# A change to a kernel

A Trainium2 kernel in raw Bass. Each change is traced through the code before it is run; then its result is given, and at the end why.

## The inputs

From the reference program:

~~~python
kernel_name = 'mk_conv_seq_d4_conv_nchw128_r2_a26876'
~~~

The reference program's inputs, by name, type and shape:

~~~text
x: float32 [4, 64, 32, 32]
L0_conv_w1: float32 [64, 64]
L0_conv_b1: float32 [64]
L0_conv_w2: float32 [64, 64]
L0_conv_b2: float32 [64]
L0_conv_w3: float32 [64, 64]
L0_conv_b3: float32 [64]
L0_conv_wd1: float32 [64, 64]
L0_conv_bd1: float32 [64]
L0_conv_wd2: float32 [64, 64]
L0_conv_bd2: float32 [64]
L0_conv_alpha: float32 []
L1_conv_w1: float32 [64, 64, 3, 3]
L1_conv_alpha1: float32 [1]
L1_conv_gamma1: float32 [64]
L1_conv_beta1: float32 [64]
L1_conv_w2: float32 [64, 64, 3, 3]
L1_conv_alpha2: float32 [1]
L1_conv_gamma2: float32 [64]
L1_conv_beta2: float32 [64]
L2_conv_w1: float32 [64, 64, 3, 3]
L2_conv_w2: float32 [64, 64, 3, 3]
L2_conv_gamma1: float32 [64]
L2_conv_beta1: float32 [64]
L2_conv_mean1: float32 [64]
L2_conv_var1: float32 [64]
L2_conv_gamma2: float32 [64]
L2_conv_beta2: float32 [64]
L2_conv_mean2: float32 [64]
L2_conv_var2: float32 [64]
L3_conv_w1: float32 [16, 64]
L3_conv_g1: float32 [16]
L3_conv_b1: float32 [16]
L3_conv_x_min: float32 [16, 4]
L3_conv_x_max: float32 [16, 4]
L3_conv_y_min: float32 [16, 4]
L3_conv_y_max: float32 [16, 4]
L3_conv_g2: float32 [64]
L3_conv_b2: float32 [64]
~~~

## The kernel

This version passes the check below. Parts that the changes do not touch are left out, as marked.

~~~python
from contextlib import ExitStack
import concourse.bass as bass
from concourse import mybir
F32 = mybir.dt.float32
BF16 = mybir.dt.bfloat16
F32R = mybir.dt.float32r
ALU = mybir.AluOpType
ACT = mybir.ActivationFunctionType
AX = mybir.AxisListType
NB, C, H, W = 4, 64, 32, 32
S2 = W // 2
HW = H * W
HALF = H * S2
JT = HW // 128
PITCH = S2 + 1
PAD = 1 + (H + 2) * PITCH + 1
OC, BOX = 16, 4
EPS = 1e-5
MAGIC = 12582912.0
QN, QP = -4.0, 3.0
LEVELS = 15.0
PIECES = 8
LSQ_G = float((C * C * 9 * QP) ** -0.5)
(P_B1, P_B2, P_B3, P_BD1, P_BD2, P_ALPHA, P_LA, P_L1G, P_L1B, P_L2G, P_L2B, P_L2M, P_L2V, P_G1, P_BT1,
 P_G2, P_BT2, P_XMAX, P_XMIN, P_YMAX, P_YMIN, P_W1) = (
    0, 1, 2, 3, 4, 5, 6, 8, 10, 12, 14, 16, 18, 20, 21, 22, 38, 54, 118, 182, 246, 310)
P_COLS = 326
K_ID, K_AVG2, K_AVG8, K_AVGQ, K_IR, K_IR1, K_JW, K_JW1, K_MASK = 0, 128, 256, 384, 512, 544, 576, 608, 640
K_COLS = 644
HEAD = 6
WA_COLS = 640 + HEAD
NA, NBW = 384, 192
WARM = 7
RELU_DVE = (0, 8)
D_AFTER = 3
H_BANK, HT_BANK, AVG_BANK = 6, 4, 5
BANKS = ((6, 4, 5, 0), (7, 1, 2, 3))
def c_after(b):
    return 5
def b_after(b):
    return 1 if b == 0 else 0
def attention_uses():
    uses = [("C", 0), ("B", 0)]
    for b in range(NB):
        for t in range(JT):
            uses.append(("S", b * JT + t))
            if b == 0 and t == 1:
                uses.append(("D", 0))
            if b + 1 < NB and t in (b_after(b), c_after(b), D_AFTER):
                uses.append(({b_after(b): "B", c_after(b): "C", D_AFTER: "D"}[t], b + 1))
    return uses
def build(nc, x, wa, wconv, par, cst, out):
    uses = attention_uses()
    by_act, by_dve = [], []
# ... lines 55 to 59 left out
    with ExitStack() as ctx:
        def sb(name, shape, dt=F32):
            return ctx.enter_context(nc.sbuf_tensor(name, [128] + shape, dt))
        def sem(name):
            return ctx.enter_context(nc.semaphore(name))
        def sems(name, n):
            return [sem(f"{name}{i}") for i in range(n)]
        parm = sb("parm", [P_COLS])
        consts = sb("consts", [K_COLS])
# ... lines 69 to 99 left out
        hmv = sb("hmv", [2])
        h_dev, h_v, h_ve_t, h_recip, h_rstd, h_gain, h_mg = (sb(n, [1]) for n in (
            "h_dev", "h_v", "h_ve_t", "h_recip", "h_rstd", "h_gain", "h_mg"))
        h_a = sb("h_a", [1])
        h_b = sb("h_b", [1])
        st2 = sb("st2", [OC, 6])
        f_mean, f_v, f_recip, f_rstd, f_mg, f_mgr = (sb(n, [OC]) for n in (
            "f_mean", "f_v", "f_recip", "f_rstd", "f_mg", "f_mgr"))
        f_dev = sb("f_dev", [OC, 2])
        f_sq = sb("f_sq", [OC, 2])
        f_a = sb("f_a", [OC])
        f_b = sb("f_b", [OC])
        att = ExitStack()
        def sa(name, shape, dt=F32):
            return att.enter_context(nc.sbuf_tensor(name, [128] + shape, dt))
# ... lines 115 to 138 left out
        hs = sb("hs", [HALF])
        hblk = sb("hblk", [OC, 128])
        edge_buf = [rows_w[:].rearrange("q o n -> q (o n)")] + [box_t[:, i, :] for i in range(3)]
        xf, fo, ts = (box_t[:, i, :].rearrange("q (o n) -> q o n", o=OC) for i in range(3))
        ps = ctx.enter_context(nc.psum_tensor("ps", [128, 8, 512], F32))
        def slot(u):
            n = slot_of[u]
            return ps[:, 2 * n:2 * n + 2, :].rearrange("q a n -> q (a n)")
        y_of = (y1, y2, y3)
        def image(part, b, kh=1, ds=0, q=slice(0, 128)):
            first = 1 + PITCH * kh + ds
            return img[q, part, b, first:first + H * PITCH].rearrange("q (r s) -> q r s", s=PITCH)[:, :, 0:S2]
        def head(p):
            return wbc[:, 256 + p:257 + p]
        def as_rows(t):
            return t.rearrange("q (r s) -> q r s", s=S2)
        x_in = sems("x_in", NB)
        par_in, wa_in, cst_in, wconv_in = (sem(n) for n in ("par_in", "wa_in", "cst_in", "wconv_in"))
# ... lines 157 to 166 left out
        wq_zero, borders_zero, hblk_zero = (sem(n) for n in ("wq_zero", "borders_zero", "hblk_zero"))
# ... lines 168 to 175 left out
        x15_ready, xi_ready = sem("x15_ready"), sem("xi_ready")
        h_raw, h_mv, h_avg, h_var, h_vavg, h_ve, h_sqrt, h_ab, h_ready = (sem(n) for n in (
            "h_raw", "h_mv", "h_avg", "h_var", "h_vavg", "h_ve", "h_sqrt", "h_ab", "h_ready"))
        tr_ready, hblk_act, hblk_dve = sem("tr_ready"), sem("hblk_act"), sem("hblk_dve")
        t_ready, ts_act, f_ready = sem("t_ready"), sem("ts_act"), sem("f_ready")
        xt_ready, xf_ready = sem("xt_ready"), sem("xf_ready")
        f_stat, f_avg, f_sqr, f_vavg, f_ve, f_sqrt, f_bias, f_scale, f_add, f_out = (sem(n) for n in (
            "f_stat", "f_avg", "f_sqr", "f_vavg", "f_ve", "f_sqrt", "f_bias", "f_scale", "f_add", "f_out"))
        chain = sem("dve_chain")
        pchain = sem("pool_chain")
        stored, f_out_dve = sem("stored"), sem("f_out_dve")
        warm = spin[:]
        block = ctx.enter_context(nc.Block())
        @block.sync
        def _(sp):
            sp.dma_start(xd[:, 0, :], x[:, 0:HALF]).then_inc(x_in[0], 16)
            sp.wait_ge(wa_in, 16)
            sp.dma_start(wdd[:], wa[:, 256 + HEAD:WA_COLS]).then_inc(wdd_in, 16)
            sp.dma_start(parm[:], par).then_inc(par_in, 16)
            sp.dma_start(xd[:, 1, :], x[:, HALF:2 * HALF]).then_inc(x_in[1], 16)
            sp.dma_start(consts[:], cst).then_inc(cst_in, 16)
            for b in range(2, NB):
                sp.dma_start(xd[:, b, :], x[:, b * HALF:(b + 1) * HALF]).then_inc(x_in[b], 16)
            sp.dma_start(wraw[:].rearrange("q k n -> q (k n)"), wconv).then_inc(wconv_in, 16)
            for g in range(4):
                by_dve_relu = sum(o < 4 * (g + 1) for o in RELU_DVE)
                sp.wait_ge(f_out, 4 * (g + 1) - by_dve_relu)
                sp.wait_ge(f_out_dve, by_dve_relu)
                sp.dma_start(out[:, 512 * g:512 * (g + 1)],
                             fo[:, 4 * g:4 * g + 4, :].rearrange("q o n -> q (o n)")).then_inc(stored, 16)
            sp.wait_ge(stored, 64)
        @block.tensor
        def _(pe):
            mm = nc.tensor.matmul
            pe.wait_ge(warm_zero, 1)
            def keep_warm(n):
                for _ in range(n):
                    mm(ps[:, 6, :], warm[:, 0:128], warm, start=True, stop=True)
            keep_warm(WARM)
            def wait_slot(n):
                if n >= 3:
                    if uses[n - 3][0] == "D":
                        pe.wait_ge(d_done, by_dve[n - 3])
                    else:
                        pe.wait_ge(act_step, by_act[n - 3])
                        if n == 4:
                            pe.wait_ge(b_first, 2)
            def project(n, kind, b):
# ... lines 224 to 226 left out
                if kind == "C":
                    if b >= 2:
                        pe.wait_ge(gen[0], b - 1)
                    for p in range(2):
# ... lines 231 to 233 left out
                        last = mm(o[across, 0:HALF], wbc[q, 128 + 64 * p:192 + 64 * p], xd[q, b, :],
                                  start=True, stop=True)
                    last.then_inc(bc_ready, 1)
                    return
                if kind == "D" and b == 0:
# ... lines 239 to 271 left out
            def values(g):
                b, t = divmod(g, JT)
                y = ps[:, 6 + b % 2, :]
                if g == 0:
                    mm(y, wds[:], xd[:, b, :], start=True, stop=False)
                pe.wait_ge(dz_ready, g + 1)
                for p in range(2):
                    last = mm(y[64 * p:64 * p + 64, :], dz[:, g % 4, :], probs[:, g % 3, 512 * p:512 * p + 512],
                              start=False, stop=t == JT - 1)
                last.then_inc(pv_done, 1)
# ... lines 282 to 294 left out
            def arrived(k, b, part):
                if k == 3:
                    pe.wait_ge(q_ready, b + 1)
                else:
                    pe.wait_ge((hi_done, lo_done)[part], NB * k + b + 1)
            def main_taps(k, b, part, begin=True):
                arrived(k, b, part)
                for kh in range(3):
                    mm(ps[:, BANKS[k % 2][b], :], wq[:, k, kh, :], image(part, b, kh),
                       start=begin and part == kh == 0, stop=False)
# ... lines 305 to 319 left out
            def swap_images():
                swaps[0] += 2
                pe.wait_ge(sides_done, swaps[0])
            def convolve(k, b, begin=True):
                main_taps(k, b, 0, begin)
                main_taps(k, b, 1, begin)
            def convolve_rest(k):
                side_taps(k, 0, 1)
                convolve(k, 2)
                swap_images()
                side_taps(k, 1, 0, stop=True)
                arrived(k, 3, 0)
                arrived(k, 3, 1)
                side_taps(k, 2, 3, begin=True)
                convolve(k, 3, begin=False)
                swap_images()
                side_taps(k, 3, 2, stop=True)
            def keep_busy(n, bank):
                for _ in range(n):
                    mm(ps[:, bank, :], ident_bf[:], spin[:], start=True, stop=True)
            def average(k):
                spare = BANKS[1 - k][3]
                keep_busy(4, spare)
                pe.wait_ge(bn_mv[k], 1)
                mm(ps[:, BANKS[1 - k][0], 0:2], consts[:, K_AVG2:K_AVG2 + 128], mv[:, k, :],
                   start=True, stop=True).then_inc(bn_avg[k], 1)
                keep_busy((9, 15)[k], spare)
# ... lines 347 to 375 left out
            def residual(b, s):
                col = xi[:, b, :].rearrange("q (r s) -> q r s", s=S2)[:, :, s]
                pick = ident_bf[:].rearrange("q (p o x) -> q p o x", p=2, x=BOX)
                for x_ in range(BOX):
                    last = mm(ps[32 * x_:32 * x_ + 32, BANKS[1][b], 32 * s:32 * s + 32], col, pick[:, :, :, x_],
                              start=True, stop=True)
                return last
            def bottleneck(b):
                pe.wait_ge(xi_ready, b + 1)
                for i in range(3):
                    last = mm(ps[32 * b:32 * b + 32, H_BANK, :], wp[:, i, :], xi[:, b, :], start=i == 0, stop=i == 2)
                return last
            def residuals(b, h):
                for s in range(8 * h, 8 * h + 8):
                    last = residual(b, s)
                last.then_inc(xt_ready, 1)
            bottleneck(0)
            main_taps(3, 2, 0)
# ... lines 394 to 405 left out
            pe.wait_ge(h_mv, 1)
            mm(ps[:, AVG_BANK, 0:2], consts[:, K_AVG8:K_AVG8 + 128], hmv[:], start=True, stop=True).then_inc(h_avg, 1)
            keep_busy(3, BANKS[0][3])
            pe.wait_ge(h_var, 1)
            mm(ps[:, HT_BANK, 0:1], consts[:, K_AVG8:K_AVG8 + 128], h_v[:], start=True, stop=True).then_inc(h_vavg, 1)
            residuals(2, 0)
            residuals(2, 1)
            keep_busy(3, BANKS[0][3])
            pe.wait_ge(h_ready, 1)
            for sq in range(4):
                cols = slice(128 * sq, 128 * sq + 128)
                last = mm(ps[:, HT_BANK, cols], hs[:, cols], consts[:, K_ID:K_ID + 128], start=True, stop=True)
            last.then_inc(tr_ready, 1)
            residuals(3, 0)
            residuals(3, 1)
            keep_busy(2, BANKS[0][3])
            pe.wait_ge(hblk_act, 2)
            pe.wait_ge(hblk_dve, 2)
            pe.wait_ge(rows_ready, PIECES)
            pe.wait_ge(cols_placed, NB)
            def box_rows(g):
                pe.wait_ge(xf_ready, g + 1)
                for o in range(4 * g, 4 * g + 4):
                    last = mm(ps[:, BANKS[1][g], 128 * (o % 4):128 * (o % 4) + 128], hblk[:, o, :], rows_w[:, o, :],
                              start=True, stop=True)
                last.then_inc(t_ready, 1)
            def box_columns(g):
                pe.wait_ge(ts_act, g + 1)
                for o in range(4 * g, 4 * g + 4):
                    for x_ in range(BOX):
                        last = mm(ps[32 * x_:32 * x_ + 32, BANKS[0][g], 128 * (o % 4):128 * (o % 4) + 128],
                                  ts[:, o, 32 * x_:32 * x_ + 32],
                                  cols_blk[:, BOX * o + x_].rearrange("q b j -> q (b j)"), start=True, stop=True)
                last.then_inc(f_ready, 1)
            box_rows(0)
            box_rows(1)
            box_columns(0)
            box_rows(2)
            box_columns(1)
            box_rows(3)
            box_columns(2)
            box_columns(3)
            pe.wait_ge(f_stat, 1)
            avg, means, variances = consts[:, K_AVGQ:K_AVGQ + 128], ps[:, BANKS[1][0], 0:OC], ps[:, BANKS[1][1], 0:OC]
            mm(means, avg, st2[:, :, 1], start=True, stop=False)
            mm(means, avg, st2[:, :, 4], start=False, stop=True).then_inc(f_avg, 1)
            mm(variances, avg, st2[:, :, 2], start=True, stop=False)
            mm(variances, avg, st2[:, :, 5], start=False, stop=False)
            pe.wait_ge(f_sqr, 1)
            mm(variances, avg, f_sq[:, :, 0], start=False, stop=False)
            mm(variances, avg, f_sq[:, :, 1], start=False, stop=True).then_inc(f_vavg, 1)
        @block.scalar
        def _(act):
            act.dma_start(wbc[:], wa[:, 0:256 + HEAD]).then_inc(wa_in, 16)
            def run(o, i, f, **kw):
                return nc.scalar.activation(o, i, f, **kw)
            def b_out(b):
                act.wait_ge(bc_ready, 2 * b + 1)
                run(b32[:, b % 2, :], slot(("B", b)), ACT.Identity, bias=head(P_B1)).then_inc(act_step, 1)
            def c_out(b):
                act.wait_ge(bc_ready, 2 * b + 2)
                run(c32[:, b % 2, :], slot(("C", b))[:, 0:HALF], ACT.Identity, bias=nb2[:], scale=-1.0)\
                    .then_inc(act_step, 1)
            def exponentials(g):
                act.wait_ge(max_ready, g + 1)
                if g >= 3:
                    act.wait_ge(pv_done, g - 2)
                run(probs[:, g % 3, :], slot(("S", g)), ACT.Exp, bias=nmax[:, g:g + 1], scale=-1.0,
                    accum_out=zsum[:, g:g + 1]).then_inc(act_step, 1)
            def image_out(k, b, src, func, **kw):
                run(image(0, b), as_rows(src), func, **kw).then_inc(hi_done, 1)
                run(y_of[k][:, b, :], src, func, **kw).then_inc(gen[k], 1)
            def block0_out(b):
                act.wait_ge(pv_done, JT * (b + 1))
                image_out(0, b, ps[:, 6 + b % 2, :], ACT.Identity, bias=bd[:])
# ... lines 481 to 483 left out
            act.wait_ge(bc_ready, 1)
            run(c32[:, 0, :], slot(("C", 0))[:, 0:HALF], ACT.Identity, bias=nb2[:], scale=-1.0).then_inc(act_step, 1)
            act.wait_ge(bc_ready, 2)
            run(b32[:, 0, HALF:HW], slot(("B", 0))[:, HALF:HW], ACT.Identity, bias=head(P_B1))\
# ... lines 488 to 520 left out
            def inner(b):
                act.wait_ge(conv_done[2], b + 1)
                if b < 2:
                    act.wait_ge(gen[2], b + 3)
                else:
                    act.wait_ge(q_ready, b - 1)
                run(tmp[:, b % 2, :], ps[:, BANKS[0][b], :], ACT.Relu, bias=ev_bias[:, 0:1], scale=ev_scale[:, 0:1])\
                    .then_inc(q_relu, 1)
            def outer_out(b):
                act.wait_ge(sum_ready, b + 1)
                image_out(2, b, tmp[:, b % 2, :], ACT.Relu, bias=bn_b[:, 1:2])
            def scaled(b):
                act.wait_ge(gen[2], b + 1)
                run(x15[:, b, :], y3[:, b, :], ACT.Identity, bias=ev_bias[:, 1:2], scale=LEVELS)\
                    .then_inc(x15_ready, 1)
# ... lines 536 to 547 left out
            def x_out(b):
                act.wait_ge(xt_ready, 2 * (b + 1))
                run(xf[:, :, 32 * b:32 * b + 32], ps[:, BANKS[1][b], :].rearrange("q (j o) -> q o j", o=OC), ACT.Copy,
                    scale=1.0 / LEVELS).then_inc(xf_ready, 1)
            def rows_out(g):
                act.wait_ge(t_ready, g + 1)
                run(ts[:, 4 * g:4 * g + 4, :].rearrange("q o n -> q (o n)"), ps[:, BANKS[1][g], :], ACT.Copy)\
                    .then_inc(ts_act, 1)
            act.wait_ge(rows_ready, PIECES)
            x_out(0)
            x_out(1)
            act.wait_ge(h_ve, 1)
            run(h_rstd[:], h_recip[:], ACT.Sqrt).then_inc(h_sqrt, 1)
            act.wait_ge(h_ab, 2)
            run(hs[:].rearrange("q (s r) -> q r s", r=H), ps[:, H_BANK, :].rearrange("q (r s) -> q r s", s=S2),
                ACT.Relu, bias=h_b[:], scale=h_a[:]).then_inc(h_ready, 1)
            x_out(2)
            act.wait_ge(hblk_zero, 1)
            act.wait_ge(tr_ready, 1)
            for q in range(2):
                rows = slice(32 * q, 32 * q + 32)
                run(hblk[rows, :, rows], ps[rows, HT_BANK, :].rearrange("q (m o) -> q o m", o=OC), ACT.Copy)\
                    .then_inc(hblk_act, 1)
            x_out(3)
            for g in range(4):
                rows_out(g)
            act.wait_ge(f_ve, 1)
            run(f_rstd[:], f_recip[:], ACT.Sqrt).then_inc(f_sqrt, 1)
            act.wait_ge(f_bias, 1)
            for o in range(OC):
                if o not in RELU_DVE:
                    act.wait_ge(f_add, o + 1)
                    run(fo[:, o, :], fo[:, o, :], ACT.Relu, bias=f_b[:, o:o + 1]).then_inc(f_out, 1)
        @block.vector
        def _(dve):
            V = nc.vector
            links = [0]
            def link(ins):
                links[0] += 1
                ins.then_inc(chain, 1)
                dve.wait_ge(chain, links[0])
# ... lines 589 to 594 left out
            dve.wait_ge(wa_in, 16)
            V.tensor_scalar(nb2[:], head(P_B2), -1.0, None, ALU.mult).then_inc(biases, 1)
            V.tensor_tensor(bd[:], head(P_BD1), head(P_BD2), ALU.add).then_inc(biases, 1)
            V.tensor_copy(b3b[:], head(P_B3).to_broadcast([128, 128])).then_inc(w_sum, 1)
            def first_half_of_b():
                dve.wait_ge(bc_ready, 2)
                for cols in (slice(0, 128), slice(128, HALF)):
                    V.tensor_scalar(b32[:, 0, cols], slot(("B", 0))[:, cols], head(P_B1), None, ALU.add)\
                        .then_inc(b_first, 1)
            def value_weights():
                dve.wait_ge(w_fold, 1)
                alpha = head(P_ALPHA)
                V.tensor_scalar(wval[:], ps[:, 7, 0:64], alpha, None, ALU.mult).then_inc(w_val, 1)
                link(V.tensor_scalar(brow[:], ps[:, 7, 64:128], alpha, None, ALU.mult))
            def d_out(b):
                dve.wait_ge(d_ready, b + 1)
                if b >= 2:
                    dve.wait_ge(dz_ready, JT * (b - 1))
                both = slot(("D", b)).rearrange("q (p n) -> q p n", p=2)[:, :, 0:256]
                V.tensor_tensor(d32[:, b % 2].rearrange("q (p t) c -> q p t c", p=2),
                                both.rearrange("q p (t c) -> q p t c", c=C),
                                brow[:].unsqueeze(1).unsqueeze(1).to_broadcast([128, 2, JT // 2, C]), ALU.add)\
                    .then_inc(d_done, 1)
            def normalise(g):
                b, t = divmod(g, JT)
                dve.wait_ge(act_step, act_after[("S", g)])
                V.reciprocal(rz[:, g:g + 1], zsum[:, g:g + 1]).then_inc(rz_ready, 1)
                dve.wait_ge(rz_ready, g + 1)
                if t == 0:
                    dve.wait_ge(d_done, b + 1)
                if g >= 4:
                    dve.wait_ge(pv_done, g - 3)
                V.tensor_scalar(dz[:, g % 4, :], d32[:, b % 2, t, :], rz[:, g:g + 1], None, ALU.mult)\
                    .then_inc(dz_ready, 1)
            def low_part(k, b):
                dve.wait_ge(hi_done, NB * k + b + 1)
                dve.wait_ge(gen[k], b + 1)
                V.tensor_tensor(image(1, b), as_rows(y_of[k][:, b, :]), image(0, b).bitcast(F32), ALU.subtract)\
                    .then_inc(lo_done, 1)
            def place_b(k, src, nbw):
                for half in range(2):
                    q = slice(64 * half, 64 * half + 64)
                    o = slice(64 * (1 - half), 64 * (1 - half) + 64)
                    yield wq[q, k, 3:3 + nbw, o], src[q, NA:NA + 64 * nbw].rearrange("q (a n) -> q a n", n=64)
# ... lines 639 to 649 left out
            def lsq_clip(k):
                dve.wait_ge(wconv_in, 16)
                link(V.tensor_scalar(wtmp[:, k, :], wraw[:, k, :], lsq_r[:, k:k + 1], QP, ALU.mult, ALU.min))
            def lsq_round(k):
                w = wtmp[:, k, :]
                link(V.tensor_scalar(w, w, QN, MAGIC, ALU.max, ALU.add))
            def lsq_main(k):
                dve.wait_ge(wq_zero, 1)
                V.tensor_scalar(wq[:, k, 0:3, :], wtmp[:, k, 0:NA].rearrange("q (a n) -> q a n", n=128), MAGIC, None,
                                ALU.subtract).then_inc(wq_ready[k], 3)
            def lsq_side(k):
                for o, i in place_b(k, wtmp[:, k, :], 3):
                    V.tensor_scalar(o, i, MAGIC, None, ALU.subtract).then_inc(wq_ready[k], 1)
            def tanh_max(k):
                dve.wait_ge(tanh_done, k - 1)
                V.tensor_reduce(wmax[:, k - 2:k - 1], wraw[:, k, 0:NA], AX.X, ALU.max, apply_absolute_value=True)\
                    .then_inc(wmax_part, 1)
            def tanh_scale():
                dve.wait_ge(wmax_done, 1)
                link(V.tensor_scalar(wden[:], wmax_all[:], 2.0, None, ALU.mult))
                link(V.reciprocal(wden[:], wden[:]))
# ... lines 671 to 693 left out
                V.tensor_reduce(nmax[:, i:i + 1], slot(("S", i)), AX.X, ALU.min).then_inc(max_ready, 1)
# ... lines 695 to 739 left out
            def inner_normalisation():
                eg, eb, em = (parm[:, p:p + 2] for p in (P_L2G, P_L2B, P_L2M))
                dve.wait_ge(ev_sqrt, 1)
                link(V.tensor_tensor(ev_gain[:], ev_rstd[:], eg, ALU.mult))
                link(V.tensor_tensor(ev_shift[:], em, ev_gain[:], ALU.mult))
                link(V.tensor_tensor(ev_add[:], eb, ev_shift[:], ALU.subtract))
                link(V.tensor_scalar(ev_bias[:], ev_add[:], LEVELS, None, ALU.mult))
                link(V.tensor_scalar(ev_scale[:, 0:1], ev_gain[:, 0:1], 2.0, None, ALU.mult))
                V.tensor_scalar(ev_scale[:, 1:2], ev_gain[:, 1:2], 2.0 / LEVELS, None, ALU.mult).then_inc(ev_ready, 1)
                dve.wait_ge(ev_ready, 1)
            def link_stats(k, b):
                dve.wait_ge(conv_done[k], b + 1)
                link(V.bn_stats(st[:, k, b, :], ps[:, BANKS[k][b], :]))
# ... lines 753 to 766 left out
            def add_residual(b):
                if b >= 2:
                    dve.wait_ge(gen[2], b - 1)
                V.scalar_tensor_tensor(tmp[:, b % 2, :], ps[:, BANKS[1][b], :], bn_a[:, 1:2], y1[:, b, :],
                                       ALU.mult, ALU.add).then_inc(sum_ready, 1)
            def round_inner(b):
                v = tmp[:, b % 2, :]
                dve.wait_ge(q_relu, b + 1)
                V.tensor_scalar(q_in[:, b % 2, :], v, MAGIC, MAGIC, ALU.add, ALU.subtract).then_inc(q_int, 1)
                dve.wait_ge(q_int, b + 1)
                V.tensor_scalar(image(0, b), as_rows(q_in[:, b % 2, :]), LEVELS, None, ALU.min).then_inc(q_ready, 1)
            def outer(b):
                v = tmpo[:, b % 2, :]
                dve.wait_ge(conv_done[3], b + 1)
                dve.wait_ge(x15_ready, b + 1)
                link(V.scalar_tensor_tensor(v, ps[:, BANKS[1][b], :], ev_scale[:, 1:2], x15[:, b, :],
                                            ALU.mult, ALU.add))
                link(V.tensor_scalar(xi[:, b, :], v, MAGIC, MAGIC, ALU.add, ALU.subtract))
                V.tensor_scalar(xi[:, b, :], xi[:, b, :], 0.0, LEVELS, ALU.max, ALU.min).then_inc(xi_ready, 1)
            add_residual(0)
            add_residual(1)
# ... lines 788 to 806 left out
            link(V.tensor_tensor(h_dev[:], hmv[:, 0:1], ps[:, AVG_BANK, 0:1], ALU.subtract))
            V.scalar_tensor_tensor(h_v[:], h_dev[:], h_dev[:], hmv[:, 1:2], ALU.mult, ALU.add).then_inc(h_var, 1)
            link(V.tensor_scalar(h_gain[:], parm[:, P_G1:P_G1 + 1], 1.0 / LEVELS, None, ALU.mult))
            link(V.scalar_tensor_tensor(h_mg[:], ps[:, AVG_BANK, 0:1], -1.0, h_gain[:], ALU.mult, ALU.mult))
            dve.wait_ge(h_vavg, 1)
            link(V.tensor_scalar(h_ve_t[:], ps[:, HT_BANK, 0:1], LEVELS ** -2, EPS, ALU.mult, ALU.add))
            V.reciprocal(h_recip[:], h_ve_t[:]).then_inc(h_ve, 1)
            dve.wait_ge(h_sqrt, 1)
            V.tensor_tensor(h_a[:], h_rstd[:], h_gain[:], ALU.mult).then_inc(h_ab, 1)
            V.scalar_tensor_tensor(h_b[:], h_mg[:], h_rstd[:], parm[:, P_BT1:P_BT1 + 1], ALU.mult, ALU.add)\
                .then_inc(h_ab, 1)
            dve.wait_ge(hblk_zero, 1)
            dve.wait_ge(tr_ready, 1)
            for q in range(2, 4):
                rows = slice(32 * q, 32 * q + 32)
                V.tensor_copy(hblk[rows, :, rows], ps[rows, HT_BANK, :].rearrange("q (m o) -> q o m", o=OC))\
                    .then_inc(hblk_dve, 1)
            for o in range(OC):
                if o % 4 == 0:
                    dve.wait_ge(f_ready, o // 4 + 1)
                last = V.bn_stats(st2[:, o, :], ps[:, BANKS[0][o // 4], 128 * (o % 4):128 * (o % 4) + 128])
            last.then_inc(f_stat, 1)
            dve.wait_ge(f_avg, 1)
            dve.wait_ge(f_stat, 1)
            link(V.tensor_copy(f_mean[:], ps[:, BANKS[1][0], 0:OC]))
            link(V.tensor_tensor(f_dev[:], st2[:, :, 1:5:3], f_mean[:].unsqueeze(2).to_broadcast([128, OC, 2]),
                                 ALU.subtract))
            V.scalar_tensor_tensor(f_sq[:], f_dev[:], 64.0, f_dev[:], ALU.mult, ALU.mult).then_inc(f_sqr, 1)
            link(V.scalar_tensor_tensor(f_mg[:], f_mean[:], -1.0, parm[:, P_G2:P_G2 + OC], ALU.mult, ALU.mult))
            dve.wait_ge(f_vavg, 1)
            link(V.tensor_scalar(f_v[:], ps[:, BANKS[1][1], 0:OC], 1.0 / 64, EPS, ALU.mult, ALU.add))
            V.reciprocal(f_recip[:], f_v[:]).then_inc(f_ve, 1)
            dve.wait_ge(f_sqrt, 1)
            V.tensor_tensor(f_a[:], f_rstd[:], parm[:, P_G2:P_G2 + OC], ALU.mult).then_inc(f_scale, 1)
            V.tensor_tensor(f_mgr[:], f_mg[:], f_rstd[:], ALU.mult).then_inc(f_scale, 1)
            dve.wait_ge(f_scale, 2)
            dve.wait_ge(xf_ready, NB)
            for o in range(OC):
                V.scalar_tensor_tensor(fo[:, o, :], ps[:, BANKS[0][o // 4], 128 * (o % 4):128 * (o % 4) + 128],
                                       f_a[:, o:o + 1], xf[:, o, :], ALU.mult, ALU.add).then_inc(f_add, 1)
                if o == 0:
                    V.tensor_tensor(f_b[:], f_mgr[:], parm[:, P_BT2:P_BT2 + OC], ALU.add).then_inc(f_bias, 1)
                if o - 1 in RELU_DVE:
                    dve.wait_ge(f_bias, 1)
                    dve.wait_ge(f_add, o)
                    V.tensor_scalar(fo[:, o - 1, :], fo[:, o - 1, :], f_b[:, o - 1:o], 0.0, ALU.add, ALU.max)\
                        .then_inc(f_out_dve, 1)
        @block.gpsimd
        def _(pool):
            G = nc.gpsimd
            links = [0]
            def link(ins):
                links[0] += 1
                ins.then_inc(pchain, 1)
                pool.wait_ge(pchain, links[0])
            G.memset(wq[:].bitcast(F32), 0.0).then_inc(wq_zero, 1)
            pool.wait_ge(wq_zero, 1)
            pool.wait_ge(cst_in, 16)
            G.tensor_copy(ident_bf[:], consts[:, K_ID:K_ID + 128]).then_inc(id_ready, 1)
            pool.wait_ge(id_ready, 1)
            def pieces(t):
                n = C * W // PIECES
                return [t[:, n * p:n * (p + 1)] for p in range(PIECES)]
            def edge(i, offset, table):
                n = C // PIECES
                for p in range(PIECES):
                    G.tensor_tensor(edge_buf[i][:, n * W * p:n * W * (p + 1)].rearrange("q (k j) -> q k j", j=W),
                                    parm[:, offset + n * p:offset + n * (p + 1)].unsqueeze(2).to_broadcast([128, n, W]),
                                    consts[:, table:table + W].unsqueeze(1).to_broadcast([128, n, W]), ALU.add)\
                        .then_inc(edge_sum, 1)
                pool.wait_ge(edge_sum, PIECES * (i + 1))
                for v in pieces(edge_buf[i]):
                    G.tensor_scalar(v, v, 1.0, 0.0, ALU.min, ALU.max).then_inc(edge_clip, 1)
            pool.wait_ge(par_in, 16)
            w1 = parm[:, P_W1:P_W1 + OC]
            link(G.memset(wp[:], 0.0))
            link(G.tensor_copy(w1p[:, 0, :], w1))
            link(G.tensor_tensor(w1f[:], w1, w1p[:, 0, :], ALU.subtract))
            link(G.tensor_copy(w1p[:, 1, :], w1f[:]))
            link(G.tensor_tensor(w1p[:, 2, :], w1f[:], w1p[:, 1, :], ALU.subtract))
            link(G.tensor_copy(wp[0:64, :, 0:OC], w1p[0:64]))
            G.tensor_copy(wp[64:128, :, OC:2 * OC], w1p[64:128]).then_inc(wp_ready, 1)
            pool.wait_ge(wp_ready, 1)
            edge(0, P_XMAX, K_IR1)
            edge(1, P_XMIN, K_IR)
            edge(2, P_YMAX, K_JW1)
            edge(3, P_YMIN, K_JW)
            pool.wait_ge(edge_clip, 4 * PIECES)
            for hi, lo in zip(pieces(edge_buf[2]), pieces(edge_buf[3])):
                G.tensor_tensor(lo, hi, lo, ALU.subtract).then_inc(cols_ready, 1)
            for hi, lo in zip(pieces(edge_buf[0]), pieces(edge_buf[1])):
                G.tensor_tensor(hi, hi, lo, ALU.subtract).then_inc(rows_ready, 1)
            pool.wait_ge(wmax_part, 2)
            G.partition_all_reduce(wmax_all[:], wmax[:], 128, bass.bass_isa.ReduceOp.max).then_inc(wmax_done, 1)
            pool.wait_ge(wmax_done, 1)
            pool.wait_ge(pv_done, NB * JT)
            G.memset(hblk[:], 0.0).then_inc(hblk_zero, 1)
            pool.wait_ge(hblk_zero, 1)
def constants():
    import numpy as np
    k = np.zeros((128, K_COLS), np.float32)
    q = np.arange(128)
    k[:, K_ID:K_ID + 128] = np.eye(128)
    k[:, K_AVG2:K_AVG2 + 128] = (q[:, None] % 64 == q[None] % 64) / 2
    k[:, K_AVG8:K_AVG8 + 128] = (q[:, None] % 16 == q[None] % 16) / 8
    k[:, K_AVGQ:K_AVGQ + 128] = (q[:, None] // 32 == q[None] // 32) / 64
    n = np.arange(32)
    r = q % 32
    w = 8 * (q // 8 % 4) + 2 * (q // 32) + q % 2
    k[:, K_IR:K_IR + 32] = n - r[:, None]
    k[:, K_IR1:K_IR1 + 32] = n - r[:, None] + 1
    k[:, K_JW:K_JW + 32] = n - w[:, None]
    k[:, K_JW1:K_JW1 + 32] = n - w[:, None] + 1
    k[:, K_MASK:K_MASK + 4] = (q[:, None] // 2 % 4) == np.arange(4)
    return k
def kernel(**inputs):
    import numpy as np
    import concourse.bacc as bacc
    from concourse.bass_utils import run_bass_kernel_spmd
    a = {n: np.asarray(v) for n, v in inputs.items()}
    x = a["x"].reshape(NB, C, H, S2, 2).transpose(4, 1, 0, 2, 3).reshape(2 * C, NB * HALF)
    def twice(m, axis=0):
        return np.concatenate([m, m], axis=axis)
    l0 = {n: a["L0_conv_" + n] for n in ("w1", "w2", "w3", "wd1", "wd2")}
    def diagonal(m):
        z = np.zeros_like(m)
        return np.concatenate([np.concatenate([m, z], axis=1), np.concatenate([z, m], axis=1)])
    def column(v, n=1):
        return np.tile(np.ravel(v), n)[:, None]
    head = [column(a["L0_conv_" + n], 2) for n in ("b1", "b2", "b3", "bd1", "bd2")]
    head.append(column(a["L0_conv_alpha"], 128))
    wa = np.concatenate([twice(twice(l0["w1"].T), 1), diagonal(l0["w2"].T)] + head + [
        twice(twice(l0["w3"]), 1), diagonal(l0["wd1"].T), diagonal(l0["wd2"].T)], axis=1)
    def taps(w, picks):
        t = w.transpose(1, 2, 3, 0)
        return np.concatenate([np.concatenate([t[:, kh, kw, :] for kh, kw in picks[p]], axis=1) for p in range(2)])
    col = {(0, 0): 1, (1, 0): 2, (0, 1): 0, (1, 1): 1}
    main = [[(kh, col[i, o]) for kh in range(3) for o in range(2)] for i in range(2)]
    side1 = [[(kh, 2) for kh in range(3)], [(kh, 0) for kh in range(3)]]
    side2 = [[(0, 2), (1, 2), (2, 2)], [(1, 0), (2, 0), (0, 0)]]
    wconv = np.concatenate([taps(a[n], [m + s for m, s in zip(main, side)]) for n, side in (
        ("L1_conv_w1", side1), ("L1_conv_w2", side1), ("L2_conv_w1", side2), ("L2_conv_w2", side2))], axis=1)
    def everywhere(v):
        return np.broadcast_to(np.ravel(v)[None], (128, np.size(v)))
    cols = [column(a["L0_conv_" + n], 2) for n in ("b1", "b2", "b3", "bd1", "bd2")]
    cols += [column(a[n], 128) for n in ("L0_conv_alpha", "L1_conv_alpha1", "L1_conv_alpha2")]
    cols += [column(a["L1_conv_" + n], 2) for n in ("gamma1", "gamma2", "beta1", "beta2")]
    cols += [column(a["L2_conv_" + n], 2) for n in (
        "gamma1", "gamma2", "beta1", "beta2", "mean1", "mean2", "var1", "var2")]
    cols += [column(a["L3_conv_" + n], 8) for n in ("g1", "b1")]
    cols += [np.repeat(a["L3_conv_" + n].reshape(OC, BOX).T, 32, axis=0) for n in ("g2", "b2")]
    cols += [everywhere(a["L3_conv_" + n]) for n in ("x_max", "x_min", "y_max", "y_min")]
    cols.append(twice(a["L3_conv_w1"].T))
    par = np.concatenate(cols, axis=1)
    sent = {"x": x, "wa": wa, "wconv": wconv, "par": par, "cst": constants()}
    sent = {n: np.ascontiguousarray(v) for n, v in sent.items()}
    nc = bacc.Bacc("TRN2", target_bir_lowering=False, num_devices=1)
    args = [nc.dram_tensor(n, v.shape, mybir.dt.from_np(v.dtype), kind="ExternalInput").ap() for n, v in sent.items()]
    args.append(nc.dram_tensor("out", (128, OC * 128), F32, kind="ExternalOutput").ap())
    build(nc, *args)
    r = run_bass_kernel_spmd(nc, [sent], core_ids=[0])
    got = r.results[0]["out"].reshape(BOX, H, OC, NB, W)
    return np.ascontiguousarray(got.transpose(3, 2, 0, 1, 4)).reshape(NB, C, H, W)
~~~

## The check

Each version is built for the chip and then run in the instruction-level simulator with its race detector on. The run must end, and the outputs must be finite and agree with the reference within bounds. A version can fail by a data race, a semaphore race, a deadlock, NaN or inf, wrong values, a read of memory that it has not written, or a refusal by the build. The simulator fills memory that was never written with NaN and refuses most reads of bytes that still belong to an earlier tile.

## Change 1, to the kernel above

~~~diff
--- before.py
+++ after.py
@@ -25,15 +25,21 @@
  P_G2, P_BT2, P_XMAX, P_XMIN, P_YMAX, P_YMIN, P_W1) = (
     0, 1, 2, 3, 4, 5, 6, 8, 10, 12, 14, 16, 18, 20, 21, 22, 38, 54, 118, 182, 246, 310)
 P_COLS = 326
-K_ID, K_AVG2, K_AVG8, K_AVGQ, K_IR, K_IR1, K_JW, K_JW1, K_MASK = 0, 128, 256, 384, 512, 544, 576, 608, 640
-K_COLS = 644
+K_ID, K_AVG2, K_AVG8, K_AVGQ, K_IR, K_IR1, K_JW, K_JW1, K_MASK, K_EPS = (
+    0, 128, 256, 384, 512, 544, 576, 608, 640, 644)
+K_COLS = 645
 HEAD = 6
 WA_COLS = 640 + HEAD
 NA, NBW = 384, 192
 WARM = 7
-RELU_DVE = (0, 8)
+RELU_POOL = (4, 5, 6, 7, 10, 13)
+RELU_DVE = (15,)
+SUM_POOL = (0, 1, 2, 3)
 D_AFTER = 3
 H_BANK, HT_BANK, AVG_BANK = 6, 4, 5
+HT_BANKS = (4, 5)
+F_BANKS = (6, 6, 4, 4, 5, 2, 0, 7)
+F_AVG_BANK = 1
 BANKS = ((6, 4, 5, 0), (7, 1, 2, 3))
 def c_after(b):
     return 5
@@ -103,8 +109,7 @@
         h_a = sb("h_a", [1])
         h_b = sb("h_b", [1])
         st2 = sb("st2", [OC, 6])
-        f_mean, f_v, f_recip, f_rstd, f_mg, f_mgr = (sb(n, [OC]) for n in (
-            "f_mean", "f_v", "f_recip", "f_rstd", "f_mg", "f_mgr"))
+        f_mean, f_v, f_std, f_rstd, f_mg = (sb(n, [OC]) for n in ("f_mean", "f_v", "f_std", "f_rstd", "f_mg"))
         f_dev = sb("f_dev", [OC, 2])
         f_sq = sb("f_sq", [OC, 2])
         f_a = sb("f_a", [OC])
@@ -145,6 +150,10 @@
             n = slot_of[u]
             return ps[:, 2 * n:2 * n + 2, :].rearrange("q a n -> q (a n)")
         y_of = (y1, y2, y3)
+        def block_copy(q, half, copy):
+            rows, m = slice(32 * q, 32 * q + 32), 32 * q + 16 * half
+            return copy(hblk[rows, :, m:m + 16],
+                        ps[rows, HT_BANKS[half], 256 * half:256 * half + 256].rearrange("q (m o) -> q o m", o=OC))
         def image(part, b, kh=1, ds=0, q=slice(0, 128)):
             first = 1 + PITCH * kh + ds
             return img[q, part, b, first:first + H * PITCH].rearrange("q (r s) -> q r s", s=PITCH)[:, :, 0:S2]
@@ -179,8 +188,9 @@
         tr_ready, hblk_act, hblk_dve = sem("tr_ready"), sem("hblk_act"), sem("hblk_dve")
         t_ready, ts_act, f_ready = sem("t_ready"), sem("ts_act"), sem("f_ready")
         xt_ready, xf_ready = sem("xt_ready"), sem("xf_ready")
-        f_stat, f_avg, f_sqr, f_vavg, f_ve, f_sqrt, f_bias, f_scale, f_add, f_out = (sem(n) for n in (
-            "f_stat", "f_avg", "f_sqr", "f_vavg", "f_ve", "f_sqrt", "f_bias", "f_scale", "f_add", "f_out"))
+        f_stat, f_avg, f_dev_done, f_sqr, f_vavg, f_var, f_sqrt, f_bias, f_scale, f_add = (sem(n) for n in (
+            "f_stat", "f_avg", "f_dev_done", "f_sqr", "f_vavg", "f_var", "f_sqrt", "f_bias", "f_scale", "f_add"))
+        f_lin, f_sum, f_out, f_out_pool = sem("f_lin"), sem("f_sum"), sem("f_out"), sem("f_out_pool")
         chain = sem("dve_chain")
         pchain = sem("pool_chain")
         stored, f_out_dve = sem("stored"), sem("f_out_dve")
@@ -198,9 +208,14 @@
                 sp.dma_start(xd[:, b, :], x[:, b * HALF:(b + 1) * HALF]).then_inc(x_in[b], 16)
             sp.dma_start(wraw[:].rearrange("q k n -> q (k n)"), wconv).then_inc(wconv_in, 16)
             for g in range(4):
-                by_dve_relu = sum(o < 4 * (g + 1) for o in RELU_DVE)
-                sp.wait_ge(f_out, 4 * (g + 1) - by_dve_relu)
-                sp.wait_ge(f_out_dve, by_dve_relu)
+                done = range(4 * (g + 1))
+                by_dve = sum(o in RELU_DVE for o in done)
+                by_pool = sum(o in RELU_POOL or o in SUM_POOL for o in done)
+                sp.wait_ge(f_out_pool, by_pool)
+                if len(done) > by_dve + by_pool:
+                    sp.wait_ge(f_out, len(done) - by_dve - by_pool)
+                if by_dve:
+                    sp.wait_ge(f_out_dve, by_dve)
                 sp.dma_start(out[:, 512 * g:512 * (g + 1)],
                              fo[:, 4 * g:4 * g + 4, :].rearrange("q o n -> q (o n)")).then_inc(stored, 16)
             sp.wait_ge(stored, 64)
@@ -410,17 +425,19 @@
             mm(ps[:, HT_BANK, 0:1], consts[:, K_AVG8:K_AVG8 + 128], h_v[:], start=True, stop=True).then_inc(h_vavg, 1)
             residuals(2, 0)
             residuals(2, 1)
-            keep_busy(3, BANKS[0][3])
-            pe.wait_ge(h_ready, 1)
+            residuals(3, 0)
+            keep_busy(1, BANKS[0][3])
             for sq in range(4):
+                if sq % 2 == 0:
+                    pe.wait_ge(h_ready, sq // 2 + 1)
                 cols = slice(128 * sq, 128 * sq + 128)
-                last = mm(ps[:, HT_BANK, cols], hs[:, cols], consts[:, K_ID:K_ID + 128], start=True, stop=True)
-            last.then_inc(tr_ready, 1)
-            residuals(3, 0)
+                last = mm(ps[:, HT_BANKS[sq // 2], cols], hs[:, cols], consts[:, K_ID:K_ID + 128], start=True, stop=True)
+                if sq % 2:
+                    last.then_inc(tr_ready, 1)
             residuals(3, 1)
             keep_busy(2, BANKS[0][3])
-            pe.wait_ge(hblk_act, 2)
-            pe.wait_ge(hblk_dve, 2)
+            pe.wait_ge(hblk_act, 4)
+            pe.wait_ge(hblk_dve, 4)
             pe.wait_ge(rows_ready, PIECES)
             pe.wait_ge(cols_placed, NB)
             def box_rows(g):
@@ -433,27 +450,33 @@
                 pe.wait_ge(ts_act, g + 1)
                 for o in range(4 * g, 4 * g + 4):
                     for x_ in range(BOX):
-                        last = mm(ps[32 * x_:32 * x_ + 32, BANKS[0][g], 128 * (o % 4):128 * (o % 4) + 128],
+                        last = mm(ps[32 * x_:32 * x_ + 32, F_BANKS[o // 2], 128 * (o % 4):128 * (o % 4) + 128],
                                   ts[:, o, 32 * x_:32 * x_ + 32],
                                   cols_blk[:, BOX * o + x_].rearrange("q b j -> q (b j)"), start=True, stop=True)
-                last.then_inc(f_ready, 1)
+                    if o % 2:
+                        last.then_inc(f_ready, 1)
+            def final_means(h):
+                pe.wait_ge(f_stat, h + 1)
+                mm(ps[:, F_AVG_BANK, 0:48], consts[:, K_AVGQ:K_AVGQ + 128],
+                   st2[:, 8 * h:8 * h + 8, :].rearrange("q o n -> q (o n)"), start=True, stop=True).then_inc(f_avg, 1)
+            def final_variances(h):
+                pe.wait_ge(f_sqr, h + 1)
+                mm(ps[:, F_AVG_BANK, 64:80], consts[:, K_AVGQ:K_AVGQ + 128],
+                   f_sq[:, 8 * h:8 * h + 8, :].rearrange("q o n -> q (o n)"), start=True, stop=False)
+                mm(ps[:, F_AVG_BANK, 64:80], consts[:, K_AVGQ:K_AVGQ + 128],
+                   st2[:, 8 * h:8 * h + 8, 2:6:3], start=False, stop=True).then_inc(f_vavg, 1)
             box_rows(0)
             box_rows(1)
             box_columns(0)
+            box_columns(1)
             box_rows(2)
-            box_columns(1)
+            final_means(0)
             box_rows(3)
+            final_variances(0)
             box_columns(2)
             box_columns(3)
-            pe.wait_ge(f_stat, 1)
-            avg, means, variances = consts[:, K_AVGQ:K_AVGQ + 128], ps[:, BANKS[1][0], 0:OC], ps[:, BANKS[1][1], 0:OC]
-            mm(means, avg, st2[:, :, 1], start=True, stop=False)
-            mm(means, avg, st2[:, :, 4], start=False, stop=True).then_inc(f_avg, 1)
-            mm(variances, avg, st2[:, :, 2], start=True, stop=False)
-            mm(variances, avg, st2[:, :, 5], start=False, stop=False)
-            pe.wait_ge(f_sqr, 1)
-            mm(variances, avg, f_sq[:, :, 0], start=False, stop=False)
-            mm(variances, avg, f_sq[:, :, 1], start=False, stop=True).then_inc(f_vavg, 1)
+            final_means(1)
+            final_variances(1)
         @block.scalar
         def _(act):
             act.dma_start(wbc[:], wa[:, 0:256 + HEAD]).then_inc(wa_in, 16)
@@ -559,24 +582,38 @@
             act.wait_ge(h_ve, 1)
             run(h_rstd[:], h_recip[:], ACT.Sqrt).then_inc(h_sqrt, 1)
             act.wait_ge(h_ab, 2)
-            run(hs[:].rearrange("q (s r) -> q r s", r=H), ps[:, H_BANK, :].rearrange("q (r s) -> q r s", s=S2),
-                ACT.Relu, bias=h_b[:], scale=h_a[:]).then_inc(h_ready, 1)
+            for half in range(2):
+                s_ = slice(8 * half, 8 * half + 8)
+                run(hs[:].rearrange("q (s r) -> q s r", r=H)[:, s_, :],
+                    ps[:, H_BANK, :].rearrange("q (r s) -> q s r", s=S2)[:, s_, :],
+                    ACT.Relu, bias=h_b[:], scale=h_a[:]).then_inc(h_ready, 1)
+            act.wait_ge(hblk_zero, 1)
+            for half in range(2):
+                act.wait_ge(tr_ready, half + 1)
+                for q in range(2):
+                    block_copy(q, half, lambda o, i: run(o, i, ACT.Copy)).then_inc(hblk_act, 1)
             x_out(2)
-            act.wait_ge(hblk_zero, 1)
-            act.wait_ge(tr_ready, 1)
-            for q in range(2):
-                rows = slice(32 * q, 32 * q + 32)
-                run(hblk[rows, :, rows], ps[rows, HT_BANK, :].rearrange("q (m o) -> q o m", o=OC), ACT.Copy)\
-                    .then_inc(hblk_act, 1)
+            rows_out(0)
             x_out(3)
-            for g in range(4):
-                rows_out(g)
-            act.wait_ge(f_ve, 1)
-            run(f_rstd[:], f_recip[:], ACT.Sqrt).then_inc(f_sqrt, 1)
+            rows_out(1)
+            rows_out(2)
+            rows_out(3)
+            def final_sqrt(h):
+                act.wait_ge(f_var, h + 1)
+                run(f_std[:, 8 * h:8 * h + 8], f_v[:, 8 * h:8 * h + 8], ACT.Sqrt, bias=consts[:, K_EPS:K_EPS + 1],
+                    scale=1.0 / 64).then_inc(f_sqrt, 1)
+            act.wait_ge(cst_in, 16)
+            final_sqrt(0)
+            act.wait_ge(f_scale, 1)
             act.wait_ge(f_bias, 1)
+            for o in SUM_POOL:
+                run(fo[:, o, :], ps[:, F_BANKS[o // 2], 128 * (o % 4):128 * (o % 4) + 128], ACT.Identity,
+                    bias=f_b[:, o:o + 1], scale=f_a[:, o:o + 1]).then_inc(f_lin, 1)
+            final_sqrt(1)
+            act.wait_ge(f_bias, 2)
             for o in range(OC):
-                if o not in RELU_DVE:
-                    act.wait_ge(f_add, o + 1)
+                if o not in RELU_DVE + RELU_POOL + SUM_POOL:
+                    act.wait_ge(f_add, o + 1 - len(SUM_POOL))
                     run(fo[:, o, :], fo[:, o, :], ACT.Relu, bias=f_b[:, o:o + 1]).then_inc(f_out, 1)
         @block.vector
         def _(dve):
@@ -816,41 +853,77 @@
             V.scalar_tensor_tensor(h_b[:], h_mg[:], h_rstd[:], parm[:, P_BT1:P_BT1 + 1], ALU.mult, ALU.add)\
                 .then_inc(h_ab, 1)
             dve.wait_ge(hblk_zero, 1)
-            dve.wait_ge(tr_ready, 1)
-            for q in range(2, 4):
-                rows = slice(32 * q, 32 * q + 32)
-                V.tensor_copy(hblk[rows, :, rows], ps[rows, HT_BANK, :].rearrange("q (m o) -> q o m", o=OC))\
-                    .then_inc(hblk_dve, 1)
-            for o in range(OC):
-                if o % 4 == 0:
-                    dve.wait_ge(f_ready, o // 4 + 1)
-                last = V.bn_stats(st2[:, o, :], ps[:, BANKS[0][o // 4], 128 * (o % 4):128 * (o % 4) + 128])
+            for half in range(2):
+                dve.wait_ge(tr_ready, half + 1)
+                for q in range(2, 4):
+                    block_copy(q, half, V.tensor_copy).then_inc(hblk_dve, 1)
+            def box(o):
+                return ps[:, F_BANKS[o // 2], 128 * (o % 4):128 * (o % 4) + 128]
+            def final_stats(o):
+                dve.wait_ge(f_ready, max(o // 2, 2 * (o // 4) + 1 if o < 8 else 0) + 1)
+                return V.bn_stats(st2[:, o, :], box(o))
+            def eight(h):
+                return slice(8 * h, 8 * h + 8)
+            def both(h, first, n=3):
+                return ps[:, F_AVG_BANK, first:first + 8 * n].rearrange("q (o n) -> q o n", n=n)
+            def final_deviations(h):
+                c = eight(h)
+                dve.wait_ge(f_avg, h + 1)
+                dve.wait_ge(f_stat, h + 1)
+                link(V.tensor_reduce(f_mean[:, c], both(h, 0, 6)[:, :, 1:5:3], AX.X, ALU.add))
+                V.tensor_tensor(f_dev[:, c], st2[:, c, 1:5:3], f_mean[:, c].unsqueeze(2).to_broadcast([128, 8, 2]),
+                                ALU.subtract).then_inc(f_dev_done, 1)
+                dve.wait_ge(f_dev_done, h + 1)
+                V.scalar_tensor_tensor(f_sq[:, c], f_dev[:, c], 64.0, f_dev[:, c], ALU.mult, ALU.mult)\
+                    .then_inc(f_sqr, 1)
+            def final_variance(h):
+                dve.wait_ge(f_vavg, h + 1)
+                V.tensor_reduce(f_v[:, eight(h)], both(h, 64, 2), AX.X, ALU.add).then_inc(f_var, 1)
+            def final_scale(h):
+                c, p = eight(h), slice(P_G2 + 8 * h, P_G2 + 8 * h + 8)
+                dve.wait_ge(f_sqrt, h + 1)
+                link(V.reciprocal(f_rstd[:, c], f_std[:, c]))
+                V.tensor_tensor(f_a[:, c], f_rstd[:, c], parm[:, p], ALU.mult).then_inc(f_scale, 1)
+                dve.wait_ge(f_scale, h + 1)
+            def final_shift(h):
+                c, p = eight(h), slice(P_BT2 + 8 * h, P_BT2 + 8 * h + 8)
+                link(V.tensor_tensor(f_mg[:, c], f_mean[:, c], f_a[:, c], ALU.mult))
+                V.tensor_tensor(f_b[:, c], parm[:, p], f_mg[:, c], ALU.subtract).then_inc(f_bias, 1)
+            def final_sum(o):
+                V.scalar_tensor_tensor(fo[:, o, :], box(o), f_a[:, o:o + 1], xf[:, o, :], ALU.mult, ALU.add)\
+                    .then_inc(f_add, 1)
+            def final_relu(o):
+                dve.wait_ge(f_bias, 2)
+                dve.wait_ge(f_add, o + 1 - len(SUM_POOL))
+                V.tensor_scalar(fo[:, o, :], fo[:, o, :], f_b[:, o:o + 1], 0.0, ALU.add, ALU.max)\
+                    .then_inc(f_out_dve, 1)
+            for o in range(8):
+                last = final_stats(o)
             last.then_inc(f_stat, 1)
-            dve.wait_ge(f_avg, 1)
-            dve.wait_ge(f_stat, 1)
-            link(V.tensor_copy(f_mean[:], ps[:, BANKS[1][0], 0:OC]))
-            link(V.tensor_tensor(f_dev[:], st2[:, :, 1:5:3], f_mean[:].unsqueeze(2).to_broadcast([128, OC, 2]),
-                                 ALU.subtract))
-            V.scalar_tensor_tensor(f_sq[:], f_dev[:], 64.0, f_dev[:], ALU.mult, ALU.mult).then_inc(f_sqr, 1)
-            link(V.scalar_tensor_tensor(f_mg[:], f_mean[:], -1.0, parm[:, P_G2:P_G2 + OC], ALU.mult, ALU.mult))
-            dve.wait_ge(f_vavg, 1)
-            link(V.tensor_scalar(f_v[:], ps[:, BANKS[1][1], 0:OC], 1.0 / 64, EPS, ALU.mult, ALU.add))
-            V.reciprocal(f_recip[:], f_v[:]).then_inc(f_ve, 1)
-            dve.wait_ge(f_sqrt, 1)
-            V.tensor_tensor(f_a[:], f_rstd[:], parm[:, P_G2:P_G2 + OC], ALU.mult).then_inc(f_scale, 1)
-            V.tensor_tensor(f_mgr[:], f_mg[:], f_rstd[:], ALU.mult).then_inc(f_scale, 1)
-            dve.wait_ge(f_scale, 2)
+            final_deviations(0)
+            for o in range(8, 12):
+                final_stats(o)
+            final_variance(0)
+            final_stats(12)
+            final_stats(13)
+            final_scale(0)
+            final_shift(0)
+            final_stats(14)
+            final_stats(15).then_inc(f_stat, 1)
             dve.wait_ge(xf_ready, NB)
-            for o in range(OC):
-                V.scalar_tensor_tensor(fo[:, o, :], ps[:, BANKS[0][o // 4], 128 * (o % 4):128 * (o % 4) + 128],
-                                       f_a[:, o:o + 1], xf[:, o, :], ALU.mult, ALU.add).then_inc(f_add, 1)
-                if o == 0:
-                    V.tensor_tensor(f_b[:], f_mgr[:], parm[:, P_BT2:P_BT2 + OC], ALU.add).then_inc(f_bias, 1)
-                if o - 1 in RELU_DVE:
-                    dve.wait_ge(f_bias, 1)
-                    dve.wait_ge(f_add, o)
-                    V.tensor_scalar(fo[:, o - 1, :], fo[:, o - 1, :], f_b[:, o - 1:o], 0.0, ALU.add, ALU.max)\
-                        .then_inc(f_out_dve, 1)
+            final_sum(4)
+            final_sum(5)
+            final_deviations(1)
+            final_sum(6)
+            final_sum(7)
+            final_variance(1)
+            final_scale(1)
+            final_sum(8)
+            final_shift(1)
+            for o in range(9, OC):
+                final_sum(o)
+            for o in RELU_DVE:
+                final_relu(o)
         @block.gpsimd
         def _(pool):
             G = nc.gpsimd
@@ -902,6 +975,21 @@
             pool.wait_ge(pv_done, NB * JT)
             G.memset(hblk[:], 0.0).then_inc(hblk_zero, 1)
             pool.wait_ge(hblk_zero, 1)
+            def pool_sum(o):
+                pool.wait_ge(f_lin, SUM_POOL.index(o) + 1)
+                G.tensor_tensor(fo[:, o, :], fo[:, o, :], xf[:, o, :], ALU.add).then_inc(f_sum, 1)
+                pool.wait_ge(f_sum, SUM_POOL.index(o) + 1)
+                G.tensor_scalar(fo[:, o, :], fo[:, o, :], 0.0, None, ALU.max).then_inc(f_out_pool, 1)
+            def pool_relu(o):
+                pool.wait_ge(f_bias, o // 8 + 1)
+                pool.wait_ge(f_add, o + 1 - len(SUM_POOL))
+                G.tensor_scalar(fo[:, o, :], fo[:, o, :], f_b[:, o:o + 1], 0.0, ALU.add, ALU.max)\
+                    .then_inc(f_out_pool, 1)
+            pool.wait_ge(xf_ready, NB)
+            for o in SUM_POOL:
+                pool_sum(o)
+            for o in RELU_POOL:
+                pool_relu(o)
 def constants():
     import numpy as np
     k = np.zeros((128, K_COLS), np.float32)
@@ -918,6 +1006,7 @@
     k[:, K_JW:K_JW + 32] = n - w[:, None]
     k[:, K_JW1:K_JW1 + 32] = n - w[:, None] + 1
     k[:, K_MASK:K_MASK + 4] = (q[:, None] // 2 % 4) == np.arange(4)
+    k[:, K_EPS] = EPS
     return k
 def kernel(**inputs):
     import numpy as np
~~~

### Trace

1. Hunks in order.
- Constants: `K_EPS` = 644, `K_COLS` = 645, work lists `RELU_POOL`, `RELU_DVE`, `SUM_POOL`, `HT_BANKS` = (4, 5), `F_BANKS`, `F_AVG_BANK` = 1.
- Tensors: `f_recip` and `f_mgr` leave, `f_std` enters.
- `block_copy` copies half a head block.
- Semaphores: `f_ve` leaves; `f_dev_done`, `f_var`, `f_lin`, `f_sum`, `f_out_pool` enter.
- sync: new store counts.
- tensor: transposes in two banks, `residuals(3, 0)` moved, `F_BANKS` outputs, statistics in two groups.
- scalar: two-part `hs`, block copies before `x_out(2)`, interleaved `rows_out`, `final_sqrt`, four Identity outputs.
- vector: the final normalisation in halves.
- gpsimd: `pool_sum`, `pool_relu`.
- `constants()`: fills column 644.

2. Names and space. Both `consts` and the `cst` array use `K_COLS`, so column 644 arrives with `cst_in`. Scalar waits `cst_in` 16 before `final_sqrt(0)`. Two 64-byte tensors leave, one enters, and 4 bytes are added: space shrinks. No printed line still names `f_recip`, `f_mgr` or `f_ve`. A few semaphores more do not come near the 256 on the core, of which some are reserved, by the printed declarations, though part of them is left out.

3. Two-part `hs`. Half 0 writes s = 0..7, columns 0..255; half 1 writes 256..511. Tensor reads columns 0..255 (sq 0, 1) after `h_ready` 1 and the rest after 2. Does the bank 4 write hit a live value? `ps[:, HT_BANK, 0:1]` was read before `h_ve`, which precedes `h_rstd`, `h_ab` and `h_ready`. The average in bank 5 was read by the linked `h_mg`, also before `h_ab`. Scalar reads bank 6 during this, and tensor touches only 4 and 5. Closed by `act.wait_ge(h_ab, 2)`.

4. `block_copy`. Old source: all 512 columns as (m 32, o 16). New half 1: columns 256..511, m = 16..31, destination `32q+16 .. 32q+31`. Shapes are 32×16×16 both sides. Scalar takes quadrants 0, 1 and vector 2, 3. Do they collide in a bank? The Trainium skill (PSUM) says different quadrants of one bank may be accessed together. Tensor writes bank 5 while bank 4 is read; reading of bank 5 waits `tr_ready` 2. Counts: 2 halves × 2 quadrants = 4, matching both `hblk` waits.

5. `residuals(3, 0)` before the transposes writes bank 3. Its reader `outer(3)` finishes before its `xi_ready` increment; the bottleneck for b = 3 and hence `h_mv` need that, although the lines that call it are left out. It was already behind `h_mv`, and no wait was removed that guarded bank 3: `h_ready` itself depends on the same statistics. `x_out(3)` waits 8 `xt_ready`, reached after `residuals(3, 1)`, before any `box_rows`.

6. Deadlock walk, tensor against scalar. Tensor: rows 0, rows 1, columns 0 (`ts_act` 1), columns 1 (2), rows 2 (`xf_ready` 3), means 0 (`f_stat` 1), rows 3 (`xf_ready` 4), variances 0 (`f_sqr` 1), columns 2, 3, means 1, variances 1. Scalar: `x_out(2)`, `rows_out(0)`, `x_out(3)`, rows 1, 2, 3. Of the `x_out` calls, rows 0 and 1 need only `x_out(0)`, `x_out(1)`. `rows_out(3)` needs `t_ready` 4, behind means 0; this needs vector's stats 0..7, needing `f_ready` 4 from columns 1 and thus `rows_out(1)`: earlier. No cycle.

7. Vector against the others. `final_deviations(0)` needs `f_avg` 1, given by means 0. Its `f_sqr` 1 frees variances 0 and columns 2. Stats 8..11 wait 5, 5, 6, 6. `final_variance(0)` waits `f_vavg` 1, issued earlier. `final_scale(0)` waits `f_sqrt` 1 from scalar, after `rows_out(3)`. Scalar then waits `f_scale` 1 and `f_bias` 1, both given before vector needs `f_sqrt` 2. The second half: `f_stat` 2, means 1, `f_sqr` 2, variances 1, `f_var` 2, sqrt 1. `f_bias` 2 follows. Gpsimd waits on nothing that waits on gpsimd, except sync. Free.

8. `f_ready` values. There are eight increments, one per odd o. Stats 0..3 wait 2, stats 4..7 wait 4, then o//2 + 1: 5, 6, 7, 8. Banks: o 0..3 in 6; 4..7 in 4; 8, 9 in 5; 10, 11 in 2; 12, 13 in 0; 14, 15 in 7. Each bank is therefore complete before its first read, so no tensor write meets a vector read.

9. Reuse of banks by `box_columns`. Bank 2 held rows 2: `box_columns(2)` waits `ts_act` 3, the end of `rows_out(2)`. Bank 7 held rows 0, bank 0 only warm-up output. Bank 5 and 4 block copies end before the `hblk` waits. Bank 1 for the averages held rows 1: `box_columns(1)` waited `ts_act` 2 before means 0. Each group is at its own `128*(o % 4)` offset and accumulates nothing.

10. Is bank 1 overwritten too early for half 1? Means 1 waits `f_stat` 2, from `final_stats(15)`. Vector issued this after waiting `f_sqrt` 1, which depends on `f_var` 1, the end of the read of columns 64..79. Columns 0..47 were read before `f_sqr` 1. Variances 1 waits `f_sqr` 2, after the linked mean read. Its start clears the bank's bits, but no other group is open.

11. Scalar reads bank 6 for o 0..3 beside vector. After `final_shift(0)` vector touches banks 7, 4, 1, 4, 1, 5, 2, 0, 7, never 6; tensor writes 0, 7 and 1. No collision.

12. Arithmetic. `consts` AVGQ × 48 columns averages all six statistics; `1:5:3` picks 1 and 4, summed: the old two-matmul mean. Variance: `f_sq` plus columns 2, 5, sixteen outputs, reduced over pairs. The sqrt takes f_v/64 + EPS; the reciprocal follows. `f_b` = beta − mean·a equals the old form. The moving operand of rank 3 against a flat output occurs already in `residual`. The 2-element reduce writes eight columns, matching `f_mean[:, c]`.

13. Output counts. `f_add` runs o = 4..15, so o + 1 − 4 fits: o = 4 waits 1, o = 10 waits 7, o = 15 waits 12. Sync: g = 0 pool 4; g = 1 pool 8; g = 2 pool 9, scalar 3 (8, 9, 11); g = 3 pool 10, scalar 5, vector 1. Total 16. Each semaphore has one producer engine issuing in the order counted.

14. Gpsimd hazards. `pool_sum` reads scalar's `fo` after `f_lin`, then waits `f_sum` before the in-place max. The Trainium skill (GPSIMD) warns that consecutive Pool instructions are no barrier between cores; here there is a wait, and other blocks are disjoint. All operands are SBUF, so the no-PSUM rule holds. `f_b` as a per-partition scalar is float32. `fo` shares `box_t` with `edge_buf[2]`; its gpsimd readers ended before `rows_ready`, waited on before any output.

15. Vector read-after-write: mean linked, `f_dev_done`, reciprocal linked, `f_scale` waited, `f_mg` linked, `f_bias` and `f_add` waited in `final_relu`. None bare.

16. Weighing. No fault was found. The riskiest new access is the reuse of bank 1 by means 1, closed by `pe.wait_ge(f_stat, h + 1)` behind vector's `f_sqrt` wait. The forecast is a pass, with a small residue for builder rules on new operand forms.

Verdict before the run: it passes the check (chance of passing: 88 in 100).

### Result

The version passed the check.

## Why change 1 passed

A near version failed with a data race:

~~~text
PsumBankConflict: PSUM bank conflict (core 0): DVE READ(ps) and the earlier PE WRITE(ps) both use PSUM bank 4, partitions 64-95, and nothing orders them: the earlier instruction is PE instruction #708 and engine DVE is only synchronized with PE instructions through #706.
Prior Instruction I-946 :  PE Matmult out=[dt.float32@ps_set+2432:[[4096, 128], [1, 128]]] in=[dt.float32@consts_set:[[645, 128], [1, 128]], dt.float32@hs_set+384:[[512, 128], [1, 128]]] start_tensor_calc=True stop_tensor_calc=True tile_size=(128, 128) tile_position=(0, 0)  update:S[tr_ready]++1
[cut]
~~~

From that version to this one (the hunks that bear on the fault; 3 others are left out):

~~~diff
--- before.py
+++ after.py
@@ -38,4 +38,7 @@
 D_AFTER = 3
 H_BANK, HT_BANK, AVG_BANK = 6, 4, 5
+HT_BANKS = (4, 5)
+F_BANKS = (6, 6, 4, 4, 5, 2, 0, 7)
+F_AVG_BANK = 1
 BANKS = ((6, 4, 5, 0), (7, 1, 2, 3))
 def c_after(b):
@@ -151,5 +154,5 @@
             rows, m = slice(32 * q, 32 * q + 32), 32 * q + 16 * half
             return copy(hblk[rows, :, m:m + 16],
-                        ps[rows, HT_BANK, 256 * half:256 * half + 256].rearrange("q (m o) -> q o m", o=OC))
+                        ps[rows, HT_BANKS[half], 256 * half:256 * half + 256].rearrange("q (m o) -> q o m", o=OC))
         def image(part, b, kh=1, ds=0, q=slice(0, 128)):
             first = 1 + PITCH * kh + ds
@@ -429,5 +432,5 @@
                     pe.wait_ge(h_ready, sq // 2 + 1)
                 cols = slice(128 * sq, 128 * sq + 128)
-                last = mm(ps[:, HT_BANK, cols], hs[:, cols], consts[:, K_ID:K_ID + 128], start=True, stop=True)
+                last = mm(ps[:, HT_BANKS[sq // 2], cols], hs[:, cols], consts[:, K_ID:K_ID + 128], start=True, stop=True)
                 if sq % 2:
                     last.then_inc(tr_ready, 1)
~~~

The place most likely to break is the half-by-half head transpose. Tensor signals `tr_ready` 1 after sq 1, then goes straight on to sq 2 and 3 while scalar and vector copy half 0 out of PSUM. No wait holds tensor back there except `pe.wait_ge(h_ready, sq // 2 + 1)`, which concerns scalar's `hs`, not the copies. Only the bank choice keeps it right: `HT_BANKS[sq // 2]` puts sq 2, 3 in bank 5, while `block_copy` reads half 0 from bank 4.

The near version used `HT_BANK` (4) for both. Its message names the write at `ps_set+2432` = 4·512 + 384 from `hs_set+384`, which is sq 3, as PE #708. Vector is synchronized only through #706, which by the count of matmuls is sq 1, the `tr_ready` 1 carrier. Its read of partitions 64-95 is the q = 2 copy, half 0. The columns differ (0..255 against 384..511), yet the bank and quadrant are shared.

The deciding rule is the PSUM page's: two engines must be ordered per bank × 32-partition quadrant, whatever the address. The message applies it too. The second half is ordered by `tr_ready` 2. `F_BANKS` applies the same separation to each pair of box outputs from o = 8 on, while outputs 0..7 share a bank by fours and `final_stats` waits for both pairs; the message shows nothing of those, and a version without `F_BANKS` alone is not run.

On a chip. No chip run of this version is shown, and a pass in the simulator leaves that open.

The trace in hindsight. The forecast was right. Step 4 decided it: "Tensor writes bank 5 while bank 4 is read". The last step nevertheless named bank 1 reuse as the riskiest access, not this one.

False: step 3, "tensor touches only 4 and 5". Earlier tensor work may overlap scalar's read of bank 6: `residuals(2, 0)` and `residuals(2, 1)` write bank 2, `residuals(3, 0)` bank 3 and `keep_busy(1, BANKS[0][3])` bank 0; none is 6. Step 11, "tensor writes 0, 7 and 1": `f_bias` 1 follows `final_stats(13)`, which waits `f_ready` 7, so the bank 0 writes have ended; 7 and 1 remain. Step 7, "Gpsimd waits on nothing that waits on gpsimd, except sync": gpsimd waits for `xf_ready` 4 and `f_lin` from scalar, and scalar waits for gpsimd's `hblk_zero` before both. There is no cycle, because gpsimd gives `hblk_zero` before it waits for either.

Step 5 rests partly on left-out lines for bank 3's last reader. The pass settles for the simulator that doubt and the residue about new operand forms.

To carry over. When a producer's signal is split so that consumers start on the first half, check that the producer's second half goes to another PSUM bank (or quadrant) or waits for those readers; disjoint columns of one bank do not suffice.
